# A change to a kernel

A Trainium2 kernel in raw Bass. Each change is traced through the code before it is run; then its result is given, and at the end why.

## The inputs

From the reference program:

~~~python
kernel_name = 'mk_adaln_ffn_d1_seqx_r8_4db4c5'
_drawn_inputs = setup_inputs
def setup_inputs(seed: int=0):
    np.random.seed(seed)
    _w = jnp.asarray
    def _rec_inputs():
        import jax
        import jax.numpy as jnp
        _rk = jax.random.key(seed)
        x = -7.109e-05 + 0.9999 * jax.random.normal(jax.random.fold_in(_rk, 1), (64, 32, 512), jnp.float32)
        _lenS = 32 - jax.random.randint(jax.random.fold_in(_rk, 7), (64,), 0, max(1, 32 // 4) + 1, jnp.int32)
        _lenS2 = 32 - jax.random.randint(jax.random.fold_in(_rk, 8), (64,), 0, max(1, 32 // 4) + 1, jnp.int32)
        itok_B_0_15 = jax.random.randint(jax.random.fold_in(_rk, 11), (64,), 0, 16, jnp.int32)
        return (x, itok_B_0_15)
    x, itok_B_0_15 = _rec_inputs()
    def _L0_cond_setup():
        import jax, jax.numpy as jnp
        import numpy as np
        B, C, T = (64, 32, 512)
        S, D = (16, 32)
        key = jax.random.key(seed)
        k1, k2, k3 = jax.random.split(key, 3)
        x = jax.random.normal(k1, (B, C, T), dtype=jnp.float32)
        condition = jax.random.randint(k2, (B,), 0, S, dtype=jnp.int64)
        bound = float(np.sqrt(6.0 / C))
        weights = jax.random.uniform(k3, (S, C, D), dtype=jnp.float32, minval=-bound, maxval=bound)
        return {'x': x, 'condition': condition, 'weights': weights}
    _L0_cond_all = _L0_cond_setup()
    _L0_cond_in = {k: v for k, v in _L0_cond_all.items() if k in ('weights',)}
    del _L0_cond_all
    def _L0_ffn_setup():
        import jax, jax.numpy as jnp
        import numpy as np
        BATCH, TOK, DIM, OUT = (4, 256, 512, 512)
        E, R, TOP_K = (8, 16, 2)
        SCALING = 16.0 / R
        key = jax.random.key(seed)
        ks = jax.random.split(key, 6)
        return {'x': jax.random.normal(ks[0], (BATCH, TOK, DIM), dtype=jnp.float32), 'W_base': jax.random.normal(ks[1], (OUT, DIM), dtype=jnp.float32) / np.sqrt(DIM), 'b_base': jax.random.normal(ks[2], (OUT,), dtype=jnp.float32) * 0.01, 'W_gate': jax.random.normal(ks[3], (E, DIM), dtype=jnp.float32) * 0.01, 'A': jax.random.normal(ks[4], (E, R, DIM), dtype=jnp.float32) / np.sqrt(DIM), 'B': jax.random.normal(ks[5], (OUT, OUT // OUT * R * 0 + R), dtype=jnp.float32)[None].repeat(E, 0) * 0.0 + jax.random.normal(ks[5], (E, OUT, R), dtype=jnp.float32) * 0.02}
    _L0_ffn_all = _L0_ffn_setup()
    _L0_ffn_in = {k: v for k, v in _L0_ffn_all.items() if k in ('W_base', 'b_base', 'W_gate', 'A', 'B')}
    del _L0_ffn_all
    return {'x': x, 'itok_B_0_15': itok_B_0_15, 'L0_cond_weights': _L0_cond_in['weights'], 'L0_ffn_W_base': _L0_ffn_in['W_base'], 'L0_ffn_b_base': _L0_ffn_in['b_base'], 'L0_ffn_W_gate': _L0_ffn_in['W_gate'], 'L0_ffn_A': _L0_ffn_in['A'], 'L0_ffn_B': _L0_ffn_in['B']}
def setup_inputs(seed=0):
    import zlib
    import numpy as np
    out = dict(_drawn_inputs(seed))
    spreads = {}
    factors = {'L0_ffn_b_base': 8.0}
    for name, (base, spread) in spreads.items():
        noise = np.random.default_rng([zlib.crc32(name.encode()), seed]).standard_normal(out[name].shape)
        drawn = base * np.exp(spread * noise) if base else spread * noise
        out[name] = jnp.asarray(drawn.astype(out[name].dtype))
    for name, factor in factors.items():
        out[name] = (out[name] * factor).astype(out[name].dtype)
    return out
~~~

## The kernel

This version passes the check below. Lines that stand in the diff are not repeated here, as marked.

~~~python
import concourse.bass as bass
from concourse import mybir
from contextlib import ExitStack
def adaln_ffn_kernel(
    nc: bass.Bass,
    x: bass.AP,
    cond: bass.AP,
    cond_w: bass.AP,
    w_all: bass.AP,
    b_lora: bass.AP,
    bias: bass.AP,
    out: bass.AP,
# ... lines 13 to 18 stand in the diff
    ACT = mybir.ActivationFunctionType
    P = 128
    BATCHES, C, D = x.shape
    Q = P // C
    TILES = BATCHES // Q
    CHUNKS = D // P
    RANKS = b_lora.shape[0]
# ... lines 26 to 46 stand in the diff
            return ctx.enter_context(nc.sbuf_tensor(name, shape, dt))
        def ps(name):
# ... lines 49 to 56 stand in the diff
        b_raw = sb("b_raw", [P, OUT])
# ... lines 58 to 72 stand in the diff
        hw = [sb(f"hw{i}", [P, RANKS]) for i in range(2)]
        hwT_hi = [sb(f"hwT_hi{i}", [P, P], f32r) for i in range(2)]
        hwT_lo = [sb(f"hwT_lo{i}", [P, P], f32r) for i in range(2)]
        top = sb("top", [P, 8])
        top_ids = sb("top_ids", [P, 8], u32)
        one_hot = sb("one_hot", [P, 2, E])
        second = sb("second", [P, 1])
        total = sb("total", [P, 1])
        weight = sb("weight", [P, 1])
        route = sb("route", [P, E])
# ... lines 83 to 102 stand in the diff
        w_lo_ready = sem("w_lo_ready")
        b_hi_ready = sem("b_hi_ready")
        b_lo_ready = sem("b_lo_ready")
        first_y_done = sem("first_y_done")
        first_y_hi_ready = sem("first_y_hi_ready")
        first_y_lo_ready = sem("first_y_lo_ready")
        y_done = sem("y_done")
        y_hi_ready = sem("y_hi_ready")
        y_lo_ready = sem("y_lo_ready")
        main_done = sem("main_done")
        top_ready = sem("top_ready")
        ids_ready = sem("ids_ready")
        one_hot_ready = sem("one_hot_ready")
        second_ready = sem("second_ready")
        total_ready = sem("total_ready")
        weight_ready = sem("weight_ready")
        hw_ready = sem("hw_ready")
        hwT_done = sem("hwT_done")
        hwT_hi_ready = sem("hwT_hi_ready")
        hwT_lo_ready = sem("hwT_lo_ready")
# ... lines 123 to 146 stand in the diff
                yield bank[:, 0:D // 2], y_hi[0][:, f], y_lo[0][:, f]
# ... lines 148 to 302 stand in the diff
                                  expert_ids[:, :].unsqueeze(1).to_broadcast([P, 2, E]),
                                  top_ids[:, 0:2].unsqueeze(2).to_broadcast([P, 2, E]),
                                  ALU.is_equal).then_inc(one_hot_ready, 1)
# ... lines 306 to 312 stand in the diff
                dve.wait_ge(total_ready, t + 1)
# ... lines 314 to 423 stand in the diff
                if by_half:
# ... lines 425 to 482 stand in the diff
    from concourse import mybir as mb
    from concourse.bass_utils import run_bass_kernel_spmd as run
    batches, channels, features = inputs["x"].shape
    quarter = 128 // channels
    ranks = inputs["L0_ffn_A"].shape[0] * inputs["L0_ffn_A"].shape[1]
    half_out, half_e = features // 2, inputs["L0_ffn_A"].shape[0] // 2
    base, gate = np.asarray(inputs["L0_ffn_W_base"]), np.asarray(inputs["L0_ffn_W_gate"])
    down, up = np.asarray(inputs["L0_ffn_A"]), np.asarray(inputs["L0_ffn_B"])
    columns = []
    for h in range(2):
        experts = slice(h * half_e, (h + 1) * half_e)
        columns += [base[h * half_out:(h + 1) * half_out], down[experts].reshape(-1, features)]
    arrays = {
        "x": inputs["x"],
        "cond": np.repeat(np.asarray(inputs["itok_B_0_15"]).reshape(-1, quarter).T, channels, axis=0),
        "cond_w": inputs["L0_cond_weights"].reshape(-1, channels),
        "w_all": np.concatenate(columns + [gate], axis=0).T,
        "b_lora": up.transpose(0, 2, 1).reshape(ranks, -1),
        "bias": inputs["L0_ffn_b_base"].reshape(1, -1),
    }
    arrays = {name: np.ascontiguousarray(a) for name, a in arrays.items()}
    nc = bacc.Bacc("TRN2", target_bir_lowering=False, num_devices=1)
    args = [nc.dram_tensor(name, a.shape, mb.dt.from_np(a.dtype), kind="ExternalInput").ap()
            for name, a in arrays.items()]
    out = nc.dram_tensor("out", (batches, channels, features), mb.dt.float32, kind="ExternalOutput").ap()
    adaln_ffn_kernel(nc, *args, out)
    r = run(nc, [arrays], core_ids=[0])
    return r.results[0]["out"]
~~~

## The check

Each version is built for the chip and then run in the instruction-level simulator with its race detector on. The run must end, and the outputs must be finite and agree with the reference within bounds. A version can fail by a data race, a semaphore race, a deadlock, NaN or inf, wrong values, a read of memory that it has not written, or a refusal by the build. The simulator fills memory that was never written with NaN and refuses most reads of bytes that still belong to an earlier tile. The race detector takes semaphore waits and drains, with what follows from them, as order. Queue order serves between TensorE's matmuls and transposes, except in the row-tile case below; on another engine it does not order a compute instruction's write after an earlier compute instruction's read, whatever the distance. It also counts as data races, when nothing orders them, two engines on one PSUM bank and 32-partition quadrant, reads included; two matmuls from different row tiles of one tiling mode into one bank and quadrant; and two Pool instructions in which different Q7 cores both read or both write the same 16 partitions, the cores being counted from each operand's start partition. A wait on an engine's compute instruction covers its earlier compute instructions. Most reads of SBUF or PSUM bytes last written under another tensor's name are refused, padding included.

## Change 1, to the kernel above

~~~diff
--- before.py
+++ after.py
@@ -13,6 +13,7 @@
 ):
     f32 = mybir.dt.float32
     f32r = mybir.dt.float32r
+    bf16 = mybir.dt.bfloat16
     i32 = mybir.dt.int32
     u32 = mybir.dt.uint32
     ALU = mybir.AluOpType
@@ -26,21 +27,24 @@
     E = w_all.shape[1] - D - RANKS
     R = RANKS // E
     OUT = D
+    ROWS = cond_w.shape[0]
+    K = ROWS // P
     BASE, H, G = OUT // 2, RANKS // 2, E // 2
     HALF = BASE + H
     ALL = 2 * HALF + E
     SIDE = H + E
-    PAIRS = TILES // 2
     LAST = TILES - 1
     ORDER = [(c, n) for c in range(CHUNKS) for n in range(3)]
-    FIRST_ORDER = [(0, 0), (0, 1), (1, 0), (1, 1), (0, 2), (1, 2)] + ORDER[6:]
+    FIRST_ORDER = [(0, 0), (0, 1), (0, 2), (1, 0), (1, 1), (1, 2)] + ORDER[6:]
     STEPS = len(ORDER)
     TURN_AT, LORA_AT = 4, 9
+    FIRST_MIX_AT = 6
     LAST_TURN_AT = 1, 7
-    WARM_UP = 14
+    WARM_BEFORE, WARM_BETWEEN = 4, 1
     x_tiles = x.rearrange("(t q) c n -> t (q c) n", q=Q)
     out_tiles = out.rearrange("(t q) c n -> t (q c) n", q=Q)
     w_chunks = w_all.rearrange("(c p) n -> c p n", p=P)
+    cond_of_q = cond.rearrange("(q c) t -> c q t", c=C)[0:1, :, :].to_broadcast([P, Q, TILES])
     ctx = ExitStack()
     with ctx:
         def sb(name, shape, dt=f32):
@@ -49,8 +53,7 @@
             return ctx.enter_context(nc.psum_tensor(name, [P, 512], f32))
         def sem(name):
             return ctx.enter_context(nc.semaphore(name))
-        x_in = [sb(f"x_in{i}", [P, D]) for i in range(2)]
-        xb_all = sb("xb_all", [P, TILES * D])
+        x_sb = sb("x_sb", [P, TILES, D])
         w_raw = sb("w_raw", [P, CHUNKS, ALL])
         w_hi = sb("w_hi", [P, CHUNKS, ALL], f32r)
         w_lo = sb("w_lo", [P, CHUNKS, ALL], f32r)
@@ -58,15 +61,20 @@
         b_hi = sb("b_hi", [P, OUT], f32r)
         b_lo = sb("b_lo", [P, OUT], f32r)
         bias_sb = sb("bias_sb", [P, OUT])
-        warm = sb("warm", [P, 512], mybir.dt.bfloat16)
+        warm = sb("warm", [P, 512], bf16)
         ident = sb("ident", [P, P])
         diag_mask = sb("diag_mask", [P, Q, C])
         channel = sb("channel", [P, 1], i32)
         expert_ids = sb("expert_ids", [P, E])
+        cond_row = sb("cond_row", [P, Q, TILES], i32)
+        table = sb("table", [P, K, C])
+        table_row = sb("table_row", [P, K])
+        channel_row = sb("channel_row", [P, Q, C])
+        wanted_row = sb("wanted_row", [P, Q, C])
+        pick = sb("pick", [P, K, Q, C])
         cond_sb = sb("cond_sb", [P, TILES], i32)
         row_ids = sb("row_ids", [P, TILES], i32)
-        row_now = [sb(f"row_now{i}", [P, 1], i32) for i in range(2)]
-        mixw = [sb(f"mixw{i}", [P, C]) for i in range(2)]
+        mixw = sb("mixw", [P, TILES, C])
         mix = [sb(f"mix{i}", [P, Q, C]) for i in range(2)]
         y_hi = [sb(f"y_hi{i}", [P, D], f32r) for i in range(2)]
         y_lo = [sb(f"y_lo{i}", [P, D], f32r) for i in range(2)]
@@ -83,20 +91,27 @@
         y_ps = [ps(f"y_ps{i}") for i in range(2)]
         main_ps = [ctx.enter_context(nc.psum_tensor(f"main_ps{i}", [P, 2, 512], f32)) for i in range(2)]
         hwT_ps = [ps(f"hwT_ps{i}") for i in range(2)]
-        x_landed = [sem(f"x_landed{i}") for i in range(2)]
+        first_mixw = main_ps[1][:, 0, 0:C]
+        x_landed = [sem(f"x_landed{t}") for t in range(TILES)]
+        mixw_landed = [sem(f"mixw_landed{t}") for t in range(1, TILES)]
+        cond_row_landed = sem("cond_row_landed")
         cond_landed = sem("cond_landed")
+        table_landed = sem("table_landed")
         w_landed = [sem(f"w_landed{c}") for c in range(CHUNKS)]
         b_landed = sem("b_landed")
         bias_landed = sem("bias_landed")
-        mixw_landed = [sem(f"mixw_landed{i}") for i in range(2)]
         warm_ready = sem("warm_ready")
+        table_row_ready = sem("table_row_ready")
+        channel_row_ready = sem("channel_row_ready")
         channel_ready = sem("channel_ready")
         cleared = sem("cleared")
         mask_ready = sem("mask_ready")
         experts_ready = sem("experts_ready")
         ident_ready = sem("ident_ready")
+        wanted_ready = sem("wanted_ready")
+        pick_ready = sem("pick_ready")
+        picked = sem("picked")
         rows_ready = sem("rows_ready")
-        row_staged = sem("row_staged")
         mix_ready = sem("mix_ready")
         xb_ready = sem("xb_ready")
         w_hi_ready = sem("w_hi_ready")
@@ -123,24 +138,6 @@
         base_done = sem("base_done")
         result_ready = sem("result_ready")
         stored = sem("stored")
-        def cols(buf, t):
-            return buf[:, bass.ds(t * D, D)]
-        def over_tiles(eng, step):
-            for slot in range(2):
-                step(slot, slot, 0)
-            with eng.Fori(1, PAIRS - 1) as pair:
-                for slot in range(2):
-                    step(pair * 2 + slot, slot, pair)
-            for slot in range(2):
-                step(TILES - 2 + slot, slot, PAIRS - 1)
-        def known(t):
-            return isinstance(t, int)
-        def held(eng, value):
-            return value if known(value) else eng.to_reg(value)
-        def at_least(t, n):
-            return t >= n if known(t) else True
-        def exists(t, ahead):
-            return t + ahead < TILES if known(t) else True
         def first_halves():
             for h, bank in enumerate((y_ps[0], hwT_ps[0])):
                 f = slice(h * D // 2, (h + 1) * D // 2)
@@ -148,155 +145,152 @@
         block = ctx.enter_context(nc.Block())
         @block.sync
         def _(sp):
-            def load_x(t, slot, pair):
-                if at_least(t, 2):
-                    sp.wait_ge(y_done, t - 1)
-                    sp.wait_ge(xb_ready, t - 1)
-                sp.dma_start(x_in[slot][:, :], x_tiles[t, :, :]).then_inc(x_landed[slot], 16)
+            def load_x(t):
+                sp.dma_start(x_sb[:, t, :], x_tiles[t, :, :]).then_inc(x_landed[t], 16)
             def load_w(c):
                 sp.dma_start(w_raw[:, c, :], w_chunks[c, :, :]).then_inc(w_landed[c], 16)
-            def store(t, slot, pair):
+            sp.dma_start(cond_row[:, :, :], cond_of_q).then_inc(cond_row_landed, 16)
+            sp.dma_start(table[:, :, :], cond_w.rearrange("(p k) d -> p k d", k=K)).then_inc(table_landed, 16)
+            load_w(0)
+            load_w(1)
+            load_w(2)
+            load_w(3)
+            load_x(1)
+            sp.dma_start(b_raw[:, :], b_lora).then_inc(b_landed, 16)
+            sp.dma_start(bias_sb[:, :], bias.to_broadcast([P, OUT])).then_inc(bias_landed, 16)
+            load_x(2)
+            load_x(3)
+            for t in range(LAST):
+                if t + 4 < TILES:
+                    sp.wait_ge(y_done, t + 2)
+                    load_x(t + 4)
                 sp.wait_ge(result_ready, t + 1)
-                sp.dma_start(out_tiles[t, :, :], cols(xb_all, t)).then_inc(stored, 16)
-            sp.dma_start(cond_sb[:, :], cond).then_inc(cond_landed, 16)
-            load_x(0, 0, 0)
-            load_w(0)
-            sp.wait_ge(rows_ready, 1)
-            load_w(1)
-            load_x(1, 1, 0)
-            load_w(2)
-            sp.dma_start(bias_sb[:, :], bias.to_broadcast([P, OUT])).then_inc(bias_landed, 16)
-            load_w(3)
-            sp.dma_start(b_raw[:, :], b_lora).then_inc(b_landed, 16)
-            LEAD = 4
-            for t in range(2, LEAD):
-                load_x(t, t % 2, t // 2)
-            with sp.Fori(0, (TILES - LEAD) // 2) as pair:
-                for slot in range(2):
-                    load_x(pair * 2 + LEAD + slot, slot, pair + LEAD // 2)
-                    store(pair * 2 + slot, slot, pair)
-            for t in range(TILES - LEAD, LAST):
-                store(t, t % 2, t // 2)
+                sp.dma_start(out_tiles[t, :, :], x_sb[:, t, :]).then_inc(stored, 16)
             for half in range(2):
                 n = slice(half * BASE, (half + 1) * BASE)
                 sp.wait_ge(result_ready, LAST + half + 1)
-                sp.dma_start(out_tiles[LAST, :, n], cols(xb_all, LAST)[:, n]).then_inc(stored, 16)
+                sp.dma_start(out_tiles[LAST, :, n], x_sb[:, LAST, n]).then_inc(stored, 16)
             sp.wait_ge(stored, 16 * (TILES + 1))
         @block.gpsimd
         def _(pool):
+            pool.iota(channel_row[:, :, :], [[0, Q], [1, C]], base=0, channel_multiplier=0,
+                      allow_small_or_imprecise_dtypes=True).then_inc(channel_row_ready, 1)
+            pool.iota(table_row[:, :], [[1, K]], base=0, channel_multiplier=K,
+                      allow_small_or_imprecise_dtypes=True).then_inc(table_row_ready, 1)
+            pool.wait_ge(channel_row_ready, 1)
+            pool.wait_ge(table_row_ready, 1)
             for q in range(Q):
                 last = pool.iota(channel[q * C:(q + 1) * C, :], [[0, 1]], base=0, channel_multiplier=1)
             last.then_inc(channel_ready, 1)
-            def gather(t, slot):
-                if known(t):
-                    ids = row_ids[:, t:t + 1]
-                    if t >= 2:
-                        pool.wait_ge(mix_ready, t - 1)
-                else:
-                    ids = row_now[slot][:, :]
-                    count = held(pool, t - 3)
-                    pool.wait_ge(mix_ready, t - 1)
-                    pool.tensor_copy(ids, row_ids[:, bass.ds(t, 1)]).then_inc(row_staged, 1)
-                    pool.wait_ge(rows_ready, 1)
-                    pool.wait_ge(row_staged, count)
-                pool.indirect_dma_start(mixw[slot][:, :], None, cond_w,
-                                        bass.IndirectOffsetOnAxis(ids, 0))\
-                    .then_inc(mixw_landed[slot], 16)
-            pool.wait_ge(rows_ready, 1)
-            gather(0, 0)
-            gather(1, 1)
+            pool.wait_ge(channel_ready, 1)
             pool.memset(diag_mask[:, :, :], 0.0).then_inc(cleared, 1)
-            pool.memset(ident[:, :], 0.0).then_inc(cleared, 1)
-            pool.wait_ge(cleared, 2)
+            pool.wait_ge(cleared, 1)
             for q in range(Q):
                 last = pool.memset(diag_mask[q * C:(q + 1) * C, q, :], 1.0)
             last.then_inc(mask_ready, 1)
             pool.wait_ge(mask_ready, 1)
+            def gather(t):
+                pool.indirect_dma_start(mixw[:, t, :], None, cond_w,
+                                        bass.IndirectOffsetOnAxis(row_ids[:, t:t + 1], 0))\
+                    .then_inc(mixw_landed[t - 1], 16)
+            pool.wait_ge(rows_ready, 1)
+            gather(1)
+            gather(2)
+            pool.memset(ident[:, :], 0.0).then_inc(cleared, 1)
+            pool.wait_ge(cleared, 2)
             pool.affine_select(out=ident[:, :], in_=ident[:, :], compare_op=ALU.not_equal, fill=1.0,
                                base=0, pattern=[[-1, P]], channel_multiplier=1).then_inc(ident_ready, 1)
-            pool.wait_ge(ident_ready, 1)
             pool.iota(expert_ids[:, :], [[1, E]], base=0, channel_multiplier=0,
                       allow_small_or_imprecise_dtypes=True).then_inc(experts_ready, 1)
-            gather(2, 0)
-            def prepare(t, slot, pair):
-                if not at_least(t, 1):
-                    pool.wait_ge(bias_landed, 16)
-                pool.wait_ge(x_landed[slot], pair * 16 + 16)
-                pool.tensor_tensor(cols(xb_all, t), x_in[slot][:, :], bias_sb[:, :], ALU.add)\
-                    .then_inc(xb_ready, 1)
-                if at_least(t, 1) and exists(t, 2):
-                    gather(t + 2, slot)
-            over_tiles(pool, prepare)
+            gather(3)
+            pool.wait_ge(b_lo_ready, 1)
+            pool.wait_ge(bias_landed, 16)
+            for t in range(TILES):
+                pool.wait_ge(y_done, t + 1)
+                pool.tensor_tensor(x_sb[:, t, :], x_sb[:, t, :], bias_sb[:, :], ALU.add).then_inc(xb_ready, 1)
+                if t + 4 < TILES:
+                    gather(t + 4)
         @block.scalar
         def _(act):
+            act.dma_start(x_sb[:, 0, :], x_tiles[0, :, :]).then_inc(x_landed[0], 16)
+            act.dma_start(cond_sb[:, :], cond).then_inc(cond_landed, 16)
             def split_w(c):
                 act.wait_ge(w_landed[c], 16)
                 act.activation(w_hi[:, c, :], w_raw[:, c, :], ACT.Copy).then_inc(w_hi_ready, 1)
-            def split_y(t, slot):
+            def split_y(t):
                 act.wait_ge(y_done, t + 1)
-                if at_least(t, 2):
+                if t >= 2:
                     act.wait_ge(main_done, t - 1)
-                act.activation(y_hi[slot][:, :], y_ps[slot][:, :], ACT.Copy).then_inc(y_hi_ready, 1)
+                act.activation(y_hi[t % 2][:, :], y_ps[t % 2][:, :], ACT.Copy).then_inc(y_hi_ready, 1)
             def exp_second(t):
                 act.wait_ge(top_ready, t + 1)
                 act.activation(second[:, :], top[:, 0:1], ACT.Exp, bias=top[:, 1:2], scale=-1.0)\
                     .then_inc(second_ready, 1)
-            def split_hwT(t, slot):
+            def split_hwT(t):
                 act.wait_ge(hwT_done, t + 1)
-                if at_least(t, 2):
+                if t >= 2:
                     act.wait_ge(base_done, t - 1)
-                act.activation(hwT_hi[slot][:, :], hwT_ps[slot][:, 0:P], ACT.Copy)\
+                act.activation(hwT_hi[t % 2][:, :], hwT_ps[t % 2][:, 0:P], ACT.Copy)\
                     .then_inc(hwT_hi_ready, 1)
             split_w(0)
-            split_w(1)
             for (y, hi, _), done, ready in zip(first_halves(), (first_y_done, y_done),
                                                (first_y_hi_ready, y_hi_ready)):
                 act.wait_ge(done, 1)
                 act.activation(hi, y, ACT.Copy).then_inc(ready, 1)
+            split_w(1)
             split_w(2)
             split_w(3)
+            split_y(1)
             act.wait_ge(b_landed, 16)
             act.activation(b_hi[:, :], b_raw[:, :], ACT.Copy).then_inc(b_hi_ready, 1)
-            def step(t, slot, pair):
-                if at_least(t, 1):
-                    exp_second(t - 1)
-                if known(t) and t == LAST:
+            for t in range(1, TILES):
+                exp_second(t - 1)
+                if t == LAST:
                     exp_second(LAST)
-                if exists(t, 1):
-                    split_y(t + 1, 1 - slot)
-                if at_least(t, 1):
-                    split_hwT(t - 1, 1 - slot)
-            over_tiles(act, step)
-            split_hwT(LAST, 1)
+                else:
+                    split_y(t + 1)
+                split_hwT(t - 1)
+            split_hwT(LAST)
         @block.vector
         def _(dve):
             dve.memset(warm[:, :], 0.0).then_inc(warm_ready, 1)
+            dve.wait_ge(channel_row_ready, 1)
+            dve.wait_ge(cond_row_landed, 16)
+            dve.scalar_tensor_tensor(out=wanted_row[:, :, :],
+                                     in0=cond_row[:, :, 0:1].to_broadcast([P, Q, C]), scalar=float(C),
+                                     in1=channel_row[:, :, :], op0=ALU.mult, op1=ALU.add)\
+                .then_inc(wanted_ready, 1)
+            dve.wait_ge(table_row_ready, 1)
+            dve.wait_ge(wanted_ready, 1)
+            for k in range(K):
+                dve.tensor_scalar(pick[:, k, :, :], wanted_row[:, :, :], table_row[:, k:k + 1], None,
+                                  ALU.is_equal).then_inc(pick_ready, 1)
             dve.wait_ge(cond_landed, 16)
             dve.wait_ge(channel_ready, 1)
             dve.scalar_tensor_tensor(out=row_ids[:, :], in0=cond_sb[:, :], scalar=float(C),
                                      in1=channel[:, 0:1].to_broadcast([P, TILES]),
                                      op0=ALU.mult, op1=ALU.add).then_inc(rows_ready, 1)
-            def select(t, slot, pair):
-                dve.wait_ge(mixw_landed[slot], pair * 16 + 16)
-                dve.tensor_tensor(mix[slot][:, :, :], mixw[slot][:, :].unsqueeze(1).to_broadcast([P, Q, C]),
+            def select(t):
+                dve.wait_ge(mixw_landed[t - 1], 16)
+                if t >= 2:
+                    dve.wait_ge(y_done, t - 1)
+                dve.tensor_tensor(mix[t % 2][:, :, :],
+                                  mixw[:, t, :].unsqueeze(1).to_broadcast([P, Q, C]),
                                   diag_mask[:, :, :], ALU.mult).then_inc(mix_ready, 1)
             def low_w(c):
                 dve.wait_ge(w_hi_ready, c + 1)
                 dve.tensor_tensor(w_lo[:, c, :], w_raw[:, c, :], w_hi[:, c, :].bitcast(f32),
                                   ALU.subtract).then_inc(w_lo_ready, 1)
-            def low_y(t, slot):
+            def low_y(t):
                 dve.wait_ge(y_hi_ready, t + 1)
-                dve.tensor_tensor(y_lo[slot][:, :], y_ps[slot][:, :], y_hi[slot][:, :].bitcast(f32),
+                dve.tensor_tensor(y_lo[t % 2][:, :], y_ps[t % 2][:, :], y_hi[t % 2][:, :].bitcast(f32),
                                   ALU.subtract).then_inc(y_lo_ready, 1)
-            def route_tile(t, slot, h=None, logits=None):
-                if h is None:
-                    h, logits = main_ps[slot][:, :, BASE:HALF], main_ps[slot][:, 1, HALF:HALF + E]
-                count = held(dve, t + 1)
-                dve.wait_ge(experts_ready, 1)
-                dve.wait_ge(main_done, count)
+            def route_tile(t, h, logits):
+                dve.wait_ge(main_done, t + 1)
+                if t >= 1:
+                    dve.wait_ge(second_ready, t)
                 dve.max(top[:, :], logits).then_inc(top_ready, 1)
-                dve.wait_ge(experts_ready, 1)
-                dve.wait_ge(top_ready, count)
+                dve.wait_ge(top_ready, t + 1)
                 dve.max_index(top_ids[:, :], top[:, :], logits).then_inc(ids_ready, 1)
                 dve.wait_ge(ids_ready, t + 1)
                 dve.tensor_tensor(one_hot[:, :, :],
@@ -306,7 +300,7 @@
                 dve.wait_ge(second_ready, t + 1)
                 dve.tensor_scalar(total[:, :], second[:, :], 1.0, None, ALU.add).then_inc(total_ready, 1)
                 dve.wait_ge(one_hot_ready, t + 1)
-                if at_least(t, 1):
+                if t >= 1:
                     dve.wait_ge(hw_ready, t)
                 dve.scalar_tensor_tensor(out=route[:, :], in0=one_hot[:, 1, :], scalar=second[:, 0:1],
                                          in1=one_hot[:, 0, :], op0=ALU.mult, op1=ALU.add)
@@ -314,110 +308,100 @@
                 dve.reciprocal(weight[:, :], total[:, :]).then_inc(weight_ready, 1)
                 dve.wait_ge(weight_ready, t + 1)
                 dve.scalar_tensor_tensor(
-                    out=hw[slot][:, :].rearrange("p (h e r) -> p h e r", h=2, e=G),
+                    out=hw[t % 2][:, :].rearrange("p (h e r) -> p h e r", h=2, e=G),
                     in0=h.rearrange("p h (e r) -> p h e r", e=G),
                     scalar=weight[:, 0:1],
                     in1=route[:, :].rearrange("p (h e) -> p h e", h=2).unsqueeze(3).to_broadcast([P, 2, G, R]),
                     op0=ALU.mult, op1=ALU.mult).then_inc(hw_ready, 1)
-            def low_hwT(t, slot):
+            def low_hwT(t):
                 dve.wait_ge(hwT_hi_ready, t + 1)
-                dve.tensor_tensor(hwT_lo[slot][:, :], hwT_ps[slot][:, 0:P], hwT_hi[slot][:, :].bitcast(f32),
+                dve.tensor_tensor(hwT_lo[t % 2][:, :], hwT_ps[t % 2][:, 0:P], hwT_hi[t % 2][:, :].bitcast(f32),
                                   ALU.subtract).then_inc(hwT_lo_ready, 1)
-            def finish(t, slot):
+            def finish(t):
                 dve.wait_ge(base_done, t + 1)
                 dve.wait_ge(xb_ready, t + 1)
-                tile = cols(xb_all, t).rearrange("p (h n) -> p h n", h=2)
-                dve.tensor_tensor(tile, main_ps[slot][:, :, 0:BASE], tile, ALU.add)\
+                tile = x_sb[:, t, :].rearrange("p (h n) -> p h n", h=2)
+                dve.tensor_tensor(tile, main_ps[t % 2][:, :, 0:BASE], tile, ALU.add)\
                     .then_inc(result_ready, 1)
+            dve.wait_ge(mask_ready, 1)
+            dve.wait_ge(picked, 1)
+            dve.tensor_tensor(mix[0][:, :, :], first_mixw.unsqueeze(1).to_broadcast([P, Q, C]),
+                              diag_mask[:, :, :], ALU.mult).then_inc(mix_ready, 1)
             low_w(0)
-            dve.wait_ge(mask_ready, 1)
-            select(0, 0, 0)
-            low_w(1)
             for (y, hi, lo), have, ready in zip(first_halves(), (first_y_hi_ready, y_hi_ready),
                                                 (first_y_lo_ready, y_lo_ready)):
                 dve.wait_ge(have, 1)
                 dve.tensor_tensor(lo, y, hi.bitcast(f32), ALU.subtract).then_inc(ready, 1)
-            select(1, 1, 0)
+            low_w(1)
+            select(1)
             low_w(2)
             low_w(3)
+            low_y(1)
             dve.wait_ge(b_hi_ready, 1)
             dve.tensor_tensor(b_lo[:, :], b_raw[:, :], b_hi[:, :].bitcast(f32), ALU.subtract)\
                 .then_inc(b_lo_ready, 1)
+            select(2)
             dve.wait_ge(experts_ready, 1)
-            def step(t, slot, pair):
-                if at_least(t, 1):
-                    route_tile(t - 1, 1 - slot)
-                if exists(t, 2):
-                    select(t + 2, slot, pair + 1)
-                last = known(t) and t == LAST
-                if last:
+            for t in range(1, TILES):
+                before = main_ps[(t - 1) % 2]
+                route_tile(t - 1, before[:, :, BASE:HALF], before[:, 1, HALF:HALF + E])
+                if t + 2 < TILES:
+                    select(t + 2)
+                if t == LAST:
                     side = y_ps[0][:, 0:2 * SIDE].rearrange("p (h n) -> p h n", h=2)
-                    route_tile(LAST, 1, side[:, :, 0:H], side[:, 1, H:SIDE])
-                if at_least(t, 1):
-                    low_hwT(t - 1, 1 - slot)
-                if exists(t, 1):
-                    low_y(t + 1, 1 - slot)
-                if last:
-                    low_hwT(LAST, 1)
-                if at_least(t, 1):
-                    finish(t - 1, 1 - slot)
-            over_tiles(dve, step)
+                    route_tile(LAST, side[:, :, 0:H], side[:, 1, H:SIDE])
+                low_hwT(t - 1)
+                if t + 1 < TILES:
+                    low_y(t + 1)
+                else:
+                    low_hwT(LAST)
+                finish(t - 1)
             dve.wait_ge(xb_ready, TILES)
             for half in range(2):
                 n = slice(half * BASE, (half + 1) * BASE)
                 dve.wait_ge(base_done, LAST + half + 1)
-                dve.tensor_tensor(cols(xb_all, LAST)[:, n], main_ps[1][:, half, 0:BASE],
-                                  cols(xb_all, LAST)[:, n], ALU.add).then_inc(result_ready, 1)
+                dve.tensor_tensor(x_sb[:, LAST, n], main_ps[LAST % 2][:, half, 0:BASE], x_sb[:, LAST, n],
+                                  ALU.add).then_inc(result_ready, 1)
         @block.tensor
         def _(pe):
-            def mix_tile(t, slot, pair):
+            def warm_up(times):
+                for _ in range(times):
+                    pe.matmul(hwT_ps[1][:, :], warm[:, 0:P], warm[:, :], start=True, stop=True)
+            def mix_tile(t):
                 pe.wait_ge(mix_ready, t + 1)
-                pe.wait_ge(x_landed[slot], pair * 16 + 16)
-                if at_least(t, 2):
+                pe.wait_ge(x_landed[t], 16)
+                if t >= 2:
                     pe.wait_ge(y_lo_ready, t - 1)
                 for c in range(CHUNKS):
                     f = slice(c * P, (c + 1) * P)
-                    dst = y_ps[slot][:, f]
-                    if not at_least(t, 1) and c >= CHUNKS // 2:
+                    dst = y_ps[t % 2][:, f]
+                    if t == 0 and c >= CHUNKS // 2:
                         dst = hwT_ps[0][:, (c - CHUNKS // 2) * P:(c - CHUNKS // 2 + 1) * P]
-                    last = pe.matmul(dst, x_in[slot][:, f], mix[slot][:, :, :], start=True, stop=True)
-                    if not at_least(t, 1) and c == CHUNKS // 2 - 1:
+                    last = pe.matmul(dst, x_sb[:, t, f], mix[t % 2][:, :, :], start=True, stop=True)
+                    if t == 0 and c == CHUNKS // 2 - 1:
                         last.then_inc(first_y_done, 1)
                 last.then_inc(y_done, 1)
-            def operands(c, n, slot):
+            def operands(c, n, t):
                 y, w = ((y_hi, w_hi), (y_hi, w_lo), (y_lo, w_hi))[n]
-                return y[slot][:, c * P:(c + 1) * P], w[:, c, :]
+                return y[t % 2][:, c * P:(c + 1) * P], w[:, c, :]
             def side_columns(w):
                 first = w[:, BASE:BASE + SIDE]
                 return bass.AP(first.tensor, first.offset, [first.ap[0], [HALF, 2], [1, SIDE]])
-            def main(t, slot, steps):
-                for i in steps:
-                    c, n = (FIRST_ORDER if not at_least(t, 1) else ORDER)[i]
-                    if not at_least(t, 1):
-                        if n == 0:
-                            pe.wait_ge(w_hi_ready, c + 1)
-                        if n == 1:
-                            pe.wait_ge(w_lo_ready, c + 1)
-                        if i == 0:
-                            pe.wait_ge(first_y_hi_ready, 1)
-                        if (c, n) == (0, 2):
-                            pe.wait_ge(first_y_lo_ready, 1)
-                        if (c, n) == (CHUNKS // 2, 0):
-                            pe.wait_ge(y_lo_ready, 1)
-                    y, w = operands(c, n, slot)
-                    for half in range(2):
-                        n_cols = HALF + half * E
-                        last = pe.matmul(main_ps[slot][:, half, 0:n_cols], y,
-                                         w[:, half * HALF:half * HALF + n_cols],
-                                         start=i == 0, stop=i == STEPS - 1)
+            def main_step(t, i, c, n):
+                y, w = operands(c, n, t)
+                for half in range(2):
+                    n_cols = HALF + half * E
+                    last = pe.matmul(main_ps[t % 2][:, half, 0:n_cols], y,
+                                     w[:, half * HALF:half * HALF + n_cols],
+                                     start=i == 0, stop=i == STEPS - 1)
                 if i == STEPS - 1:
                     last.then_inc(main_done, 1)
-            def turn(t, slot):
+            def turn(t):
                 pe.wait_ge(hw_ready, t + 1)
-                if at_least(t, 2):
+                if t >= 2:
                     pe.wait_ge(hwT_lo_ready, t - 1)
-                pe.transpose(hwT_ps[slot][:, 0:P], hw[slot][:, :], ident[:, :]).then_inc(hwT_done, 1)
-            def lora(t, slot, by_half=False):
+                pe.transpose(hwT_ps[t % 2][:, 0:P], hw[t % 2][:, :], ident[:, :]).then_inc(hwT_done, 1)
+            def lora(t, by_half=False):
                 pe.wait_ge(hwT_lo_ready, t + 1)
                 parts = ((hwT_hi, b_hi), (hwT_hi, b_lo), (hwT_lo, b_hi))
                 order = [(n, half) for n in range(3) for half in range(2)]
@@ -425,58 +409,66 @@
                     order.sort(key=lambda x: x[1])
                 for n, half in order:
                     h, w = parts[n]
-                    last = pe.matmul(main_ps[slot][:, half, 0:BASE], h[slot][:, :],
+                    last = pe.matmul(main_ps[t % 2][:, half, 0:BASE], h[t % 2][:, :],
                                      w[:, half * BASE:(half + 1) * BASE],
                                      start=False, stop=n == 2, skip_group_check=True)
                     if (n, half) == order[-1] or by_half and n == 2:
                         last.then_inc(base_done, 1)
             pe.wait_ge(warm_ready, 1)
-            for _ in range(WARM_UP):
-                pe.matmul(hwT_ps[1][:, :], warm[:, 0:P], warm[:, :], start=True, stop=True)
-            mix_tile(0, 0, 0)
+            warm_up(WARM_BEFORE)
+            pe.wait_ge(table_landed, 16)
+            for k in range(K):
+                pe.wait_ge(pick_ready, k + 1)
+                last = pe.matmul(first_mixw, pick[:, k, :, :], table[:, k, :], start=k == 0, stop=k == K - 1)
+            last.then_inc(picked, 1)
+            warm_up(WARM_BETWEEN)
+            mix_tile(0)
+            for i, (c, n) in enumerate(FIRST_ORDER):
+                if i == FIRST_MIX_AT:
+                    mix_tile(1)
+                if n == 0:
+                    pe.wait_ge(w_hi_ready, c + 1)
+                if n == 1:
+                    pe.wait_ge(w_lo_ready, c + 1)
+                if i == 0:
+                    pe.wait_ge(first_y_hi_ready, 1)
+                if (c, n) == (0, 2):
+                    pe.wait_ge(first_y_lo_ready, 1)
+                if (c, n) == (CHUNKS // 2, 0):
+                    pe.wait_ge(y_lo_ready, 1)
+                main_step(0, i, c, n)
             pe.wait_ge(ident_ready, 1)
-            def begin(t, slot, pair):
-                if not at_least(t, 1):
-                    return
-                if exists(t, 1):
-                    mix_tile(t + 1, 1 - slot, pair + slot)
+            for t in range(1, LAST):
+                mix_tile(t + 1)
                 pe.wait_ge(y_lo_ready, t + 1)
-                if at_least(t, 2):
+                if t >= 2:
                     pe.wait_ge(result_ready, t - 1)
-            def step(t, slot, pair):
-                if known(t) and t == LAST:
-                    return
-                begin(t, slot, pair)
-                main(t, slot, range(0, TURN_AT))
-                if at_least(t, 1):
-                    turn(t - 1, 1 - slot)
-                else:
-                    mix_tile(1, 1, 0)
-                main(t, slot, range(TURN_AT, LORA_AT))
-                if at_least(t, 1):
-                    if not at_least(t, 2):
-                        pe.wait_ge(b_lo_ready, 1)
-                    lora(t - 1, 1 - slot)
-                main(t, slot, range(LORA_AT, STEPS))
-            over_tiles(pe, step)
+                for i, (c, n) in enumerate(ORDER):
+                    if i == TURN_AT:
+                        turn(t - 1)
+                    if i == LORA_AT:
+                        if t == 1:
+                            pe.wait_ge(b_lo_ready, 1)
+                        lora(t - 1)
+                    main_step(t, i, c, n)
             pe.wait_ge(y_lo_ready, TILES)
             side = y_ps[0][:, 0:2 * SIDE].rearrange("p (h n) -> p h n", h=2)
-            for i in range(STEPS):
-                y, w = operands(*ORDER[i], 1)
+            for i, (c, n) in enumerate(ORDER):
+                y, w = operands(c, n, LAST)
                 last = pe.matmul(side, y, side_columns(w), start=i == 0, stop=i == STEPS - 1)
             last.then_inc(main_done, 1)
             pe.wait_ge(result_ready, LAST - 1)
-            for i in range(STEPS):
-                y, w = operands(*ORDER[i], 1)
+            for i, (c, n) in enumerate(ORDER):
+                y, w = operands(c, n, LAST)
                 for half in range(2):
-                    pe.matmul(main_ps[1][:, half, 0:BASE], y, w[:, half * HALF:half * HALF + BASE],
+                    pe.matmul(main_ps[LAST % 2][:, half, 0:BASE], y, w[:, half * HALF:half * HALF + BASE],
                               start=i == 0, stop=i == STEPS - 1)
                 if i == LAST_TURN_AT[0]:
-                    turn(LAST - 1, 0)
+                    turn(LAST - 1)
                 if i == LAST_TURN_AT[1]:
-                    turn(LAST, 1)
-                    lora(LAST - 1, 0)
-            lora(LAST, 1, by_half=True)
+                    turn(LAST)
+                    lora(LAST - 1)
+            lora(LAST, by_half=True)
 def kernel(**inputs):
     import numpy as np
     import concourse.bacc as bacc
~~~

### Trace

1. Hunks in order.
 - Constants: bf16, ROWS, K, FIRST_MIX_AT=6, warm-up counts; FIRST_ORDER becomes (0,0),(0,1),(0,2),(1,0)...; `cond_of_q` view.
 - Buffers: x_in and xb_all become x_sb [P,16,512]; mixw becomes [P,16,32]; new cond_row, table, table_row, channel_row, wanted_row, pick; row_now goes.
 - PSUM and semaphores: `first_mixw` aliases main_ps[1] bank 0; x_landed has 16, mixw_landed 15; row_staged goes.
 - Helpers `known`, `held`, `over_tiles` go; loops are unrolled.
 - SP, Pool, ACT, DVE and PE streams are rewritten for this layout.

2. Shapes. C=32, Q=4, TILES=16, D=512, ROWS=512, K=4, ALL=2*(256+64)+8=648. x_sb takes 32 KiB, as xb_all did, and x_in's 4 KiB goes. The new tables take about 3.8 KiB, so space is no issue. PSUM stays at 2+4+2=8 banks. Semaphores stay below the 256 on the core, of which some are reserved.

3. First mixing weights: are the values right? `cond_of_q` takes row q*32 of cond, that is the condition of batch t*4+q, spread over 128 partitions. wanted_row[q,c] = cond*32+c. table[p,k] holds row 4p+k, and table_row is `[[1, K]]` with multiplier 4, hence 4p+k. pick[p,k,(q,c)] is 1 in exactly one (p,k). The matmul sums pick.T @ table over k=0..3 and gives row cond*32+c at partition q*32+c, the row that the gather would fetch. All indices stay below 512, exact in fp32.

4. Legality. pick and table are both fp32, with 128 stationary columns contiguous as [4,32]; the output is [128,32] in one bank. start is set at k=0 only, so later products accumulate. `scalar_tensor_tensor` mixes an int32 and a float input; VectorE converts integer operands to fp32. The mix product takes one PSUM input and one SBUF input, which is allowed. The indirect DMA writes SBUF only.

5. Who writes before the first read? channel_row: `channel_row_ready`. cond_row: `cond_row_landed`. wanted_row: `wanted_ready`. table_row: `table_row_ready`. table: `table_landed`. pick: `pick_ready` k+1. first_mixw: `picked`. diag_mask: `mask_ready`. row_ids: `rows_ready`. Each new read has its wait.

6. Is the alias on main_ps[1] safe? PE next writes that bank in main_step(1, ...), after mix_tile(2) with mix_ready >= 3. DVE's read of first_mixw raised mix_ready to 1, and mix_tile(0) already waited on that. Meanwhile PE touches hwT_ps[1], a different bank. The start at i=0 clears the old bits.

7. Pool core mapping. The two full iotas map core k to its 16 partitions, while channel[32:64] is written by cores 0 and 1. Waits on channel_row_ready and table_row_ready stand between, then `channel_ready` before the full memset, `cleared` >= 1 before the quadrant memsets, and `mask_ready` after them. The ident memset is waited by cleared >= 2. The removed `ident_ready` wait leaves affine_select beside iota, both from partition 0 over 128, so each partition keeps its core and the buffers differ.

8. In-place bias add. Pool waits y_done t+1, so PE has finished reading x_sb[:, t, :]. PE waited x_landed[t] before those reads, so the load is ordered too. finish(t) waits xb_ready t+1 and base_done t+1; the store waits result_ready t+1. No slot is loaded twice, so x_in's reuse waits are not needed. Similarly each mixw slot is written once, and mixw_landed[t-1] is awaited at 16 by select(t).

9. mix reuse. select(2) overwrites mix[0]; it waits y_done 1, which mix_tile(0) raises. select(15) waits y_done 14, raised by mix_tile(13). These lines order the write after PE's read.

10. Route scratch on DVE, where queue order does not protect a write after a read. top: ACT reads it in exp_second(t-1), and the new `second_ready, t` orders it; max_index's read is covered by ids_ready. top_ids: one_hot_ready t was waited. one_hot: read by the unsignalled route instruction, but the later reciprocal's weight_ready wait covers it. route and weight: hw_ready t. total: weight_ready. second: ACT waits top_ready t+1, which covers DVE's earlier reads. hw[slot]: low_hwT(t-2) earlier waited hwT_hi_ready, which follows from hwT_done.

11. Start-up deadlock? Pool reaches rows_ready after mask_ready, with no need of DVE before. DVE raises wanted, pick and rows; PE raises picked; DVE makes mix 0. PE runs mix_tile(0); ACT splits both halves, then w(1). PE steps 0..5 need w_hi 2 and w_lo 2, both before select(1) on DVE. At i=6 mix_tile(1) needs gather(1), already issued. Then ACT split_y(1) gets y_done 2, b_hi follows, DVE low_y(1), b_lo and select(2). Pool's wait on b_lo_ready comes after gather(3). No cycle here.

12. First-tile order: (0,2) waits first_y_lo_ready, and (2,0) waits y_lo_ready 1, which follows y_hi_ready 1. y_ps[0] and hwT_ps[0] are read by ACT, then by DVE after ACT's increment. turn(0) overwrites hwT_ps[0] only after y_lo_ready 2.

13. Middle trip t=5. PE mix_tile(6) needs select(6) from DVE step 4, whose gather(6) Pool issued in trip 2 after y_done 3. x 6 is loaded in SP trip 2 after result_ready 2, raised at DVE step 2. y_ps[0] is free by y_lo_ready 5. main_ps[1] is free by result_ready 4. split_y(6) waits main_done 5. lora(4) waits hwT_lo_ready 5, which DVE reaches after route_tile(4), so accumulation follows the reads of h and logits.

14. End. PE's side group uses y_ps[0] after y_lo_ready 16 and raises main_done to 16. result_ready 14 comes from finish(13) at DVE step 14. ACT runs exp 14, exp 15, then split_hwT(14); PE turn(14) needs hw_ready 15, turn(15) needs 16. DVE then does low_hwT(14), lora(14) follows, low_hwT(15), finish(14), and lora(15) by half raises base_done to 16 and 17. Stores number 15+2=17, matching 16*17.

15. Weighing. No fault was found. The riskiest new access is the borrowed main_ps[1] bank, closed by `pe.wait_ge(mix_ready, t + 1)`; next is the in-place bias add, closed by `pool.wait_ge(y_done, t + 1)`. What remains is builder acceptance of the three-dimensional stationary operand and of the mixed-dtype operation, against which no printed rule speaks. The forecast is that the version should pass.

Verdict before the run: it passes the check (chance of passing: 85 in 100).

### Result

The version passed the check. It also gave the right result on a Trainium2 chip.

## Why change 1 passed

A near version failed with a data race:

~~~text
RaceCondition: Serialization hazard (Pool instruction with Q7 core 2 writing SBUF partitions 32-47 then Pool instruction with Q7 core 0 writing SBUF partitions 32-47): the earlier instruction is Pool instruction #7 and engine Pool is only synchronized with Pool instructions through #4 when the current instruction issues; two Q7 cores both reading, or both writing, the same 16 SBUF partitions at the same time can corrupt data and hang the Pool engine (seen on trn2 hardware). Make the Pool engine wait for the earlier instruction's completion before it issues the current one.
Earlier instruction:
[cut]
~~~

From that version to this one:

~~~diff
--- before.py
+++ after.py
@@ -178,7 +178,10 @@
             pool.iota(table_row[:, :], [[1, K]], base=0, channel_multiplier=K,
                       allow_small_or_imprecise_dtypes=True).then_inc(table_row_ready, 1)
+            pool.wait_ge(channel_row_ready, 1)
+            pool.wait_ge(table_row_ready, 1)
             for q in range(Q):
                 last = pool.iota(channel[q * C:(q + 1) * C, :], [[0, 1]], base=0, channel_multiplier=1)
             last.then_inc(channel_ready, 1)
+            pool.wait_ge(channel_ready, 1)
             pool.memset(diag_mask[:, :, :], 0.0).then_inc(cleared, 1)
             pool.wait_ge(cleared, 1)
@@ -186,4 +189,5 @@
                 last = pool.memset(diag_mask[q * C:(q + 1) * C, q, :], 1.0)
             last.then_inc(mask_ready, 1)
+            pool.wait_ge(mask_ready, 1)
             def gather(t):
                 pool.indirect_dma_start(mixw[:, t, :], None, cond_w,
~~~

The change puts two Pool iotas over all 128 partitions, `channel_row` and `table_row`, in front of the iotas on `channel[q * C:(q + 1) * C, :]`. Q7 cores are counted from each operand's start partition. A full iota therefore writes partitions 32-47 with core 2, and the q = 1 iota, which starts at partition 32, writes them with core 0.

Two cores writing the same 16 partitions at once is the hazard that the message states. Pool program order does not prevent it: the Trainium skill's GPSIMD page says that consecutive Pool instructions are no barrier between the cores. `pool.wait_ge(channel_row_ready, 1)` and `pool.wait_ge(table_row_ready, 1)` make both full writes complete first.

The near version lacks them and fails with core 2, then core 0, on 32-47. The pair is likely the `table_row` iota and the q = 1 `channel` iota. The full `diag_mask` memset and its q = 1 memset have the same pattern, but `pool.wait_ge(cleared, 1)` separates them in both versions.

The kernel before the change had no full Pool write ahead of the `channel` iotas, and its later full memsets came after `pool.wait_ge(rows_ready, 1)`, which follows from `channel_ready`. The near version's chip behaviour was not run.

The trace in hindsight. The forecast was right. Step 7 decided it: it sets the full iotas against `channel[32:64]`, "written by cores 0 and 1", and closes the overlap with the two waits. It also closes the next change from quadrant to full writes with `channel_ready`. Step 15 ranks the `main_ps[1]` alias and the bias add as riskier, though the near run broke in the place that step 7 closed. Recounted: 8 banks, 17 stores, base_done 16 and 17, and y_done 14 for select(15) all hold. The pass settles the doubt about the three-dimensional stationary operand and the int32 and float operands; both built and gave right values on the chip.

To carry over. When full-partition Pool instructions are added before or after Pool instructions that start at partition 32, 64 or 96, recount the Q7 cores from each start partition and look for a completion wait between them, even if the buffers differ.
